# A change to a kernel

A Trainium2 kernel in raw Bass. Each change is traced through the code before it is run; then its result is given, and at the end why.

## The inputs

From the reference program:

~~~python
kernel_name = 'mk_conv_preact_d2_conv_nchw128_r4_5c31e9'
~~~

The reference program's inputs, by name, type and shape:

~~~text
x: float32 [4, 32, 64, 64]
L0_conv_conv_a_w: float32 [16, 32, 3, 3]
L0_conv_conv_a_b: float32 [16]
L0_conv_conv_b_w: float32 [16, 32, 3, 3]
L0_conv_conv_b_b: float32 [16]
L0_conv_bn_a_gamma: float32 [16]
L0_conv_bn_a_beta: float32 [16]
L0_conv_bn_a_mean: float32 [16]
L0_conv_bn_a_var: float32 [16]
L0_conv_bn_b_gamma: float32 [16]
L0_conv_bn_b_beta: float32 [16]
L0_conv_bn_b_mean: float32 [16]
L0_conv_bn_b_var: float32 [16]
L0_conv_att_a_w: float32 [1, 18, 1, 1]
L0_conv_att_a_b: float32 [1]
L0_conv_att_b_w: float32 [1, 18, 1, 1]
L0_conv_att_b_b: float32 [1]
L0_conv_att_bn_a_gamma: float32 [1]
L0_conv_att_bn_a_beta: float32 [1]
L0_conv_att_bn_a_mean: float32 [1]
L0_conv_att_bn_a_var: float32 [1]
L0_conv_att_bn_b_gamma: float32 [1]
L0_conv_att_bn_b_beta: float32 [1]
L0_conv_att_bn_b_mean: float32 [1]
L0_conv_att_bn_b_var: float32 [1]
L0_conv_attn_a_w: float32 [1, 4, 3, 3]
L0_conv_attn_b_w: float32 [1, 4, 3, 3]
L0_conv_scale1: float32 []
L0_conv_scale2: float32 []
L1_conv_offset_w: float32 [18, 32, 3, 3]
L1_conv_offset_b: float32 [18]
L1_conv_mod_w: float32 [9, 32, 3, 3]
L1_conv_mod_b: float32 [9]
L1_conv_weight: float32 [32, 32, 3, 3]
L1_conv_bias: float32 [32]
L1_conv_gamma: float32 [32]
L1_conv_beta: float32 [32]
~~~

## The kernel

This version passes the check below. Parts that the changes do not touch are left out, as marked.

~~~python
import concourse.bass as bass
from concourse import mybir
from contextlib import ExitStack
import numpy as np
B, C, H, W = 4, 32, 64, 64
NPIX = H * W
KK = 9
BR = C // 2
P128 = B * C
PAD_T = 2
XR, XC = H + 6, W + 2
AR = H + 2
CH_ROWS = 8
NCH = H // CH_ROWS
HH = H // 2
NQ = HH // CH_ROWS
NT = B * HH
NOFF = 27
NCOL = B * NOFF
ATT_ROWS = KK * B * 2
POS_ROWS = KK * 4
MAP_ROWS = ATT_ROWS + POS_ROWS
IMLEN = H * AR
NPART = 3
NXP = NPART * B
SELK = NXP * 2 + 2
KW = KK * C
G3 = 3 * C
GW = KK * G3
STEPS = 4
ZPIECE = 10
ZLEAD = 6
ZSLOTS = HH + ZLEAD
SYNC_TAPS = 6
MAP_PARTS = ((0, 4, 5), (4, 6, 7), (6, 8, 8))
BR_EPS, ATT_EPS, GN_EPS, BN_EPS = 1e-3, 1e-5, 1e-5, 1e-5
BANK = 512
CREDIT = 4
V_CB, V_GAMMA, V_BETA, V_MEAN, V_VAR, V_ATTW, V_SCALE, V_DBIAS, V_DGAMMA, V_DBETA = range(10)
A_WGH, A_WGW, A_B, A_GAMMA, A_BETA, A_MEAN, A_VAR = range(7)
def conv_deform_kernel(nc, d, scratch, out):
    f32 = mybir.dt.float32
    bf16 = mybir.dt.bfloat16
    ALU = mybir.AluOpType
    ACT = mybir.ActivationFunctionType
    AX = mybir.AxisListType
    ds = bass.ds
    ctx = ExitStack()
    with ctx:
        def sb(name, shape, dt=f32):
            return ctx.enter_context(nc.sbuf_tensor(name, shape, dt))
        def sem(name):
            return ctx.enter_context(nc.semaphore(name))
        x_sb = sb("x_sb", [P128, NPIX])
        xpad = sb("xpad", [P128, XR, XC])
        wz = sb("wz", [P128, B, KW])
# ... lines 57 to 72 left out
        hy = sb("hy", [P128, 3, HH * B * KK])
        wzp = sb("wzp", [P128, 2, KW], bf16)
        dist = sb("dist", [P128, 2, KK * W])
        hx = sb("hx", [P128, 2, KK, 2 * W])
        prod = sb("prod", [P128, 2, GW])
        reach = sb("reach", [P128, HH * B])
        reach_c = sb("reach_c", [P128, 2])
        reach_i = sb("reach_i", [1, NT], mybir.dt.int32)
        far_code = sb("far_code", [1, 2, 2 * NT])
        tile_code = sb("tile_code", [1, NT])
        next_far = sb("next_far", [1, NT + 1], mybir.dt.int32)
        far_r = sb("far_r", [P128, 1])
        far_w = sb("far_w", [P128, KK])
        far_u = sb("far_u", [P128, KK])
        far_s = sb("far_s", [P128, C])
        zreg = sb("zreg", [P128, ZSLOTS, KW])
        preg = sb("preg", [P128, KK * HH * W], bf16)
        areg = sb("areg", [P128, NPIX])
        wreg = sb("wreg", [P128, NPIX // 2])
        sreg = sb("sreg", [P128, 4 * 3 * 2 * W + KK * NCOL])
        w0 = wreg[:, 0:KK * P128].rearrange("p (k m) -> p k m", k=KK)
        blkm = wreg[0:MAP_ROWS, KK * P128:(KK + 2) * P128].rearrange("p (s m) -> p s m", s=2)
        mapw = wreg[0:MAP_ROWS, (KK + 2) * P128:(KK + 3) * P128]
        tpart = wreg[:, :].bitcast(bf16)
        far_x = wreg[:, 0:3 * P128].rearrange("p (k m) -> p k m", k=3)
        far_z = wreg[:, 3 * P128:3 * P128 + KW]
        far_p = wreg[:, 3 * P128 + KW:3 * P128 + 2 * KW]
        stage = sreg[:, 0:12 * P128].rearrange("p (s x n) -> p s x n", s=4, x=3)
        woff = sreg[:, 12 * P128:12 * P128 + KK * NCOL].rearrange("p (k n) -> p k n", k=KK)
        xs_sb = sreg[:, 0:ZSLOTS * P128 // 2].bitcast(bf16)
        z_sb = zreg
        zflat = zreg[:, :, :].rearrange("p a n -> p (a n)")
        attpad = zflat[0:B * 2, 0:AR * AR]
        im2col = zflat[0:MAP_ROWS, AR * AR:AR * AR + IMLEN]
        wz_rep = zflat[:, AR * AR + IMLEN:AR * AR + IMLEN + KW]
        wz_rest = zflat[:, AR * AR + IMLEN + KW:AR * AR + IMLEN + 2 * KW]
        wz_parts = zflat[:, AR * AR + IMLEN + 2 * KW:AR * AR + IMLEN + 3 * KW + KW // 2].bitcast(bf16)\
            .rearrange("p (q n) -> p q n", q=3)
        xparts = zflat[:, ZSLOTS * KW - NPART * ZSLOTS * W:ZSLOTS * KW].bitcast(bf16)\
# ... lines 112 to 122 left out
        ps = ctx.enter_context(nc.psum_tensor("ps", [P128, 8 * BANK], f32))
# ... lines 124 to 178 left out
        zrow_saved = sem("zrow_saved")
# ... lines 180 to 203 left out
        far_staged = sem("far_staged")
        far_zmade = sem("far_zmade")
        far_zsaved = sem("far_zsaved")
        far_made = sem("far_made")
        far_used = sem("far_used")
        far_turns = sem("far_turns")
        offv = offs[:, :, :].rearrange("p y (b j k) -> p y b j k", b=B, j=3)
        oy_v, ox_v, mod_v = (offv[:, :, :, j, :] for j in range(3))
        def per_tile(ap):
            return ap.rearrange("p (y b k) -> p y b k", y=HH, b=B)
        dist_ps = ps[:, 0:KK * W]
        TAPS = (range(0, BANK // G3), range(BANK // G3, KK))
        def g_ps(u, h):
            at = (2 + 2 * u + h) * BANK
            return ps[:, at:at + len(TAPS[h]) * G3].rearrange("p (k r o) -> p k r o", r=3, o=C)
        tp_ps = ps[0:NPART * B * KK, 4 * BANK:5 * BANK].bitcast(bf16)
        far_ps = ps[:, 2 * BANK:2 * BANK + KW]
        def z_ps(u):
            return ps[:, (6 + u) * BANK:(6 + u) * BANK + KW]
        def pair(row):
            return xpad[:, ds(row, 2, step=HH), :]
        def col(i, n=P128):
            return small[0:n, i:i + 1]
        MV, RSTD, BS, BB, MV2, RSTD2, MVB, SQ, MEANB, DB, VARB, SC, SH, T0, T1 = \
            0, 2, 3, 4, 5, 7, 8, 10, 11, 12, 13, 14, 15, 16, 17
        ROOT_IN, ROOT_OUT, ROOT_TMP = 40, 44, 48
        PX_DMAS = 2 * KK
        NLATE = 2 * B + 5
        LOADS = [(q * CH_ROWS + (ZLEAD if q else 0), (q + 1) * CH_ROWS + ZLEAD) for q in range(NQ)]
        PIECES = [(q * ZPIECE, min((q + 1) * ZPIECE, ZSLOTS)) for q in range(NQ)]
        NORM1 = NCH // 2 + 1
        block = ctx.enter_context(nc.Block())
        FAR = H + 2
        FAR1 = 128
        def far_rows(eng, tile, turn):
            tiles, turns, code = (eng.alloc_register(n) for n in ("far_tiles", "far_turn", "far_code"))
            eng.reg_mov(tiles, 0)
            eng.reg_mov(turns, 0)
            eng.reg_load(code, next_far[0:1, 0:1])
            with eng.While(lambda: eng.snap(code, min_val=0, max_val=NT * FAR1) < NT * FAR1):
                now = eng.snap(code, min_val=0, max_val=NT * FAR1 - 1)
                t = eng.snap(now // FAR1, min_val=0, max_val=NT - 1)
                reach_t = eng.snap(now % FAR1, min_val=1, max_val=FAR)
                y, b = eng.snap(t // B, min_val=0, max_val=HH - 1), eng.snap(t % B, min_val=0, max_val=B - 1)
                tile(b, y, eng.snap(tiles, min_val=0, max_val=NT))
                eng.reg_add(tiles, tiles, 1)
                with eng.Fori(1, reach_t + 1) as e:
                    n = eng.snap(turns, min_val=0, max_val=2 * NT * FAR)
                    for i, sign in enumerate((1, -1)):
                        turn(b, y, e + 1, sign, n + i)
                    eng.reg_add(turns, turns, 2)
                eng.reg_load(code, next_far[0:1, ds(t + 1, 1)])
        @block.sync
        def _(sync):
            for q in range(4):
                n = NPIX // 4
                sync.dma_start(x_sb[:, q * n:(q + 1) * n], d["x"][:, q * n:(q + 1) * n])\
                    .then_inc(x_loaded[q], 16)
            sync.wait_ge(w0_zeroed, 1)
            for b in range(B):
                s = slice(b * C, (b + 1) * C)
                sync.dma_start(w0[s, :, s], d["w0"]).then_inc(w0_loaded, 16)
            sync.dma_start(im2col[ATT_ROWS:MAP_ROWS, :], d["pos"]).then_inc(pos_loaded, 16)
            for i in range(4):
                sync.dma_start(wz_rep[i * C:(i + 1) * C, :], d["wz"]).then_inc(wz_loaded, 16)
            sync.wait_ge(zeroed, 2)
            for b in range(B):
                s = slice(b * C, (b + 1) * C)
                sync.dma_start(woff[s, :, b * NOFF:(b + 1) * NOFF], d["woff"]).then_inc(late_loaded, 16)
                sync.dma_start(wz[s, b, :], d["wz"]).then_inc(late_loaded, 16)
            sync.dma_start(offb[:, :], d["offb"]).then_inc(late_loaded, 16)
            sync.dma_start(avg4[:, :], d["avg4"]).then_inc(late_loaded, 16)
# ... lines 276 to 278 left out
            for i, (c0, c1, saved) in enumerate(MAP_PARTS):
                sync.wait_ge(att_saved, saved + CREDIT)
                n0, n1 = c0 * CH_ROWS * AR, min(c1 * CH_ROWS * AR, IMLEN - 2)
                for t in range(KK if i < 2 else SYNC_TAPS):
                    o = (t // 3) * AR + t % 3
                    sync.dma_start(im2col[t * B * 2:(t + 1) * B * 2, n0:n1],
                                   attpad[:, o + n0:o + n1]).then_inc(im2col_ready[i], 16)
            sync.wait_ge(sig_used, NCH + CREDIT)
            sync.dma_start(px[SELK - 2:SELK, :, :], d["prow"].bitcast(bf16)).then_inc(px_ready, 16)
            def store_parts(q):
                sync.wait_ge(xparts_ready, 2 * (q + 1))
                for b in range(B):
                    sync.dma_start(scratch.rearrange("(b q c) f -> b c q f", b=B, q=NPART)
                                   [b, :, :, PIECES[q][0] * P128:PIECES[q][1] * P128],
                                   xparts[b * C:(b + 1) * C, :, PIECES[q][0] * P128:PIECES[q][1] * P128])\
                        .then_inc(xparts_stored, 16)
            def load_piece(b, q):
                f0, f1 = LOADS[q][0] * P128, LOADS[q][1] * P128
                rows = scratch.rearrange("(b r) f -> b r f", b=B)[ds(b, 1), :, f0:f1]\
                    .rearrange("b r f -> (b r) f")
                sync.dma_start(xs_sb[0:NPART * C, f0:f1], rows).then_inc(xs_loaded, 16)
                sync.dma_start(xs_sb[NPART * C:P128, f0:f1], rows[0:C, :]).then_inc(xs_loaded, 16)
            def regroup_offsets(q):
                n = CH_ROWS * W
                sync.wait_ge(px_ready, 16 * (1 + q * PX_DMAS))
                sync.wait_ge(tp_saved, q + 1 + CREDIT)
                for g in range(2):
                    for k in range(KK):
                        sync.dma_start(px[g * NXP:(g + 1) * NXP, k, q * n:(q + 1) * n],
                                       tpart[k * NXP:(k + 1) * NXP,
                                             g * HH * W + q * n:g * HH * W + (q + 1) * n])\
                            .then_inc(px_ready, 16)
            for q in range(NQ - 2):
                store_parts(q)
                regroup_offsets(q)
            store_parts(NQ - 2)
            sync.wait_ge(off_ready, HH + CREDIT)
            sync.wait_ge(xparts_stored, 16 * B * (NQ - 1))
            load_piece(0, 0)
            store_parts(NQ - 1)
            for q in range(NQ - 2, NQ):
                regroup_offsets(q)
            sync.wait_ge(xparts_stored, 16 * B * NQ)
            for q in range(1, NQ):
                sync.wait_ge(xs_loaded, 32 * q)
                load_piece(0, q)
            with sync.Fori(1, B) as b:
                for q in range(NQ):
# ... lines 327 to 337 left out
        def _(pool):
            pool.memset(w0[:, :, :], 0.0).then_inc(w0_zeroed, 1)
            pool.memset(xpad[:, :, :], 0.0).then_inc(xpad_zeroed, 1)
            pool.memset(woff[:, :, :], 0.0).then_inc(zeroed, 1)
            pool.memset(wz[:, :, :], 0.0).then_inc(zeroed, 1)
            pool.memset(attpad, 0.0).then_inc(attpad_zeroed, 1)
            pool.memset(hx[:, :, :, :], 0.0).then_inc(hx_zeroed, 1)
            c0, c1, saved = MAP_PARTS[2]
            pool.wait_ge(att_saved, saved + CREDIT)
            n0, n1 = c0 * CH_ROWS * AR, min(c1 * CH_ROWS * AR, IMLEN - 2)
            for t in range(SYNC_TAPS, KK):
                o = (t // 3) * AR + t % 3
                pool.dma_start(im2col[t * B * 2:(t + 1) * B * 2, n0:n1],
                               attpad[:, o + n0:o + n1]).then_inc(im2col_rest, 16)
            def stage_row(slot, row):
                for dx in range(3):
                    pool.tensor_copy(stage[:, slot, dx, :].rearrange("p (g x) -> p g x", g=2),
                                     pair(row)[:, :, dx:dx + W]).then_inc(row_staged, 1)
            pool.wait_ge(norm2, 2)
            for row in (2, 3, 4):
                pool.wait_ge(off_ready, row - 2 + CREDIT)
                stage_row(row % 4, row + PAD_T)
            pool.wait_ge(norm2, 4)
            with pool.Fori(1, HH // 4) as iy:
                y = iy * 4
                for u in range(4):
                    pool.wait_ge(off_ready, y + (u - 1 + CREDIT))
                    pool.sem_inc(pool_turns, 1)
                    stage_row((u + 1) % 4, y + (u + 1 + PAD_T))
            far_row = pool.alloc_register("far_row")
            def far_stage(b, y, row, sign, n):
                pool.wait_ge(far_zmade, n + CREDIT)
                pool.sem_inc(pool_turns, 1)
                for ky in range(3):
                    for g in range(2):
                        at = y + (g * HH + ky - 1 + PAD_T) + (row if sign > 0 else row * -1)
                        pool.reg_alu(far_row, at + FAR, FAR + PAD_T - 1, ALU.max)
                        pool.reg_alu(far_row, far_row, FAR + PAD_T + H, ALU.min)
                        pool.reg_alu(far_row, far_row, FAR, ALU.subtract)
                        r = pool.snap(far_row, min_val=PAD_T - 1, max_val=PAD_T + H)
                        pool.tensor_copy(far_x[:, ky, g * W:(g + 1) * W],
                                         xpad[:, ds(r, 1), 1:1 + W].rearrange("p a x -> p (a x)"))\
                            .then_inc(far_staged, 1)
            pool.wait_ge(reach_ready, 2)
            pool.wait_ge(px_ready, 16 * (1 + NQ * PX_DMAS))
            far_rows(pool, lambda b, y, n: None, far_stage)
        @block.tensor
        def _(pe):
            pe.wait_ge(norm1, 1)
            pe.wait_ge(w0_loaded, 16 * B)
            def conv_chunk(c, u):
                for t in range(KK):
                    rows = xpad[:, ds(c * CH_ROWS + (PAD_T - 1 + t // 3), CH_ROWS), t % 3:t % 3 + W]
                    mm = pe.matmul(ps[:, u * BANK:(u + 1) * BANK], w0[:, t, :], rows,
                                   start=t == 0, stop=t == KK - 1)
                mm.then_inc(conv_ready, 1)
            def att_chunk(c, u):
                pe.wait_ge(f_ready, c + (1 + CREDIT))
                pe.wait_ge(att_saved, c + (CREDIT - 1))
                pe.matmul(ps[0:B * 2, (2 + u) * BANK:(3 + u) * BANK], attw[:, :],
                          f_sb[:, ds(c * BANK, BANK)], start=True, stop=True).then_inc(att_ready, 1)
            def map_chunk(c, u):
                pe.wait_ge(sig_ready, c + (CREDIT - 1))
                rows = im2col[:, ds(c * (CH_ROWS * AR), CH_ROWS * AR)]\
                    .rearrange("p (r x) -> p r x", x=AR)[:, :, 0:W]
                pe.matmul(ps[:, (4 + u) * BANK:(5 + u) * BANK], mapw[:, :], rows,
                          start=True, stop=True).then_inc(map_ready, 1)
            conv_chunk(0, 0)
            pe.wait_ge(attw_ready, 1)
            with pe.Fori(0, NCH // 2 - 1) as ic:
                c = ic * 2
                for u in range(2):
                    if u == 0:
                        pe.wait_ge(norm1, ic + 2)
                    pe.wait_ge(f_ready, c + (u + CREDIT))
                    conv_chunk(c + (u + 1), 1 - u)
                    att_chunk(c + u, u)
# ... lines 415 to 420 left out
            pe.wait_ge(norm1, NORM1)
            pe.wait_ge(f_ready, NCH - 2 + CREDIT)
            conv_chunk(NCH - 1, 1)
            att_chunk(NCH - 1, 1)
            for i in (1, 2):
                pe.wait_ge(im2col_ready[i], 16 * (KK if i < 2 else SYNC_TAPS))
                if i == 2:
                    pe.wait_ge(im2col_rest, 16 * (KK - SYNC_TAPS))
# ... lines 429 to 431 left out
            def distance(b, y, bank=0):
                w = sel[:, ds(b, 1), :].rearrange("p a n -> p (a n)")
                first = BANK // W
                for k0, k1 in ((first, KK), (0, first)):
                    mm = pe.matmul(ps[:, bank * BANK + k0 * W:bank * BANK + k1 * W], w,
                                   px[:, k0:k1, ds(y * W, W)], start=True, stop=True)
                mm.then_inc(dist_made, 1)
            def conv_quarter(q, between=None):
                for u in range(CH_ROWS):
                    if between and u == 4:
                        between()
                    rows = q * (3 * CH_ROWS) + u * 3
                    pe.wait_ge(off_saved, q * CH_ROWS + (u - 4 + CREDIT + 1))
                    for t in range(KK):
                        if t == 2 * KK // 3 and not (isinstance(rows, int) and rows == 0):
                            pe.wait_ge(row_staged, rows)
                        mm = pe.matmul(ps[:, (u % 4) * BANK:(u % 4) * BANK + NCOL],
                                       stage[:, (u + t // 3 - 1) % 4, t % 3, :],
                                       woff[:, t, :], start=t == 0, stop=t == KK - 1)
                    mm.then_inc(off_ready, 1)
            def parts_quarter(q):
                pe.wait_ge(parts_ready, q + 1)
                pe.wait_ge(tp_saved, q + CREDIT)
                for i in range(CH_ROWS):
                    mm = pe.transpose(tp_ps[:, i * P128:(i + 1) * P128],
                                      parts[:, ds(q * CH_ROWS + i, 1), :, :, :]
                                      .rearrange("p y k q b -> p (y k q b)"), identh[:, :])
                mm.then_inc(tp_ready, 1)
            pe.wait_ge(first_staged, 9)
            conv_quarter(0)
# ... lines 462 to 466 left out
            def second():
                pe.wait_ge(dist_ready, 2)
                distance(0, 1, 6)
# ... lines 470 to 472 left out
            pe.wait_ge(dist_ready, 3)
            pe.transpose(ps[:, 6 * BANK:6 * BANK + P128], reach[:, :], identf[:, :]).then_inc(reach_t, 1)
            parts_quarter(NQ - 1)
            pe.wait_ge(reach_col, 1)
            pe.matmul(ps[0:1, 7 * BANK:7 * BANK + P128], reach_c[:, 1:2], identf[:, :],
                      start=True, stop=True).then_inc(reach_row, 1)
            pe.wait_ge(reach_read, 1)
            def z_row(n, u):
                for i in range(2):
                    mm = pe.matmul(z_ps(u), xs_sb[:, ds(n * P128, P128)], wzp[:, i, :],
                                   start=i == 0, stop=i == 1)
                return mm
            pe.wait_ge(wzp_ready, 4)
            with pe.Fori(0, B) as b:
                pe.wait_ge(xs_loaded, b * (32 * NQ) + 32)
                pe.wait_ge(zrow_saved, b * HH + CREDIT)
                for j in range(ZLEAD):
                    if j >= 2:
                        pe.wait_ge(lead_saved, b * ZLEAD + (j - 1))
                    z_row(j, j % 2).then_inc(lead_made, 1)
                with pe.Fori(0, NQ) as q:
# ... lines 494 to 496 left out
                    with pe.Fori(q * (CH_ROWS // STEPS), (q + 1) * (CH_ROWS // STEPS)) as iy:
# ... lines 498 to 502 left out
                        for i in range(STEPS):
                            u = i % 2
                            pe.wait_ge(dist_ready, turn[i])
                            if i + 2 < STEPS:
                                distance(b, y + (i + 2))
                            else:
                                distance(b4, y4 + (i + 2 - STEPS))
                            pe.wait_ge(zrow_saved, turn[i])
                            z_row(y + (ZLEAD + i), u).then_inc(zrow_made, 1)
                            pe.wait_ge(hx_ready, turn[i])
                            pe.wait_ge(g_used, turn[i])
                            for h in range(2):
                                for j, k in enumerate(TAPS[h]):
                                    mm = pe.matmul(g_ps(u, h)[:, j, :, :], hx[:, u, k, :],
                                                   z_sb[:, ds(y + (i + k // 3), 3), k * C:(k + 1) * C],
                                                   start=True, stop=True)
                            mm.then_inc(g_ready, 1)
            def far_tile(b, y, n):
                pe.wait_ge(dist_ready, n + (NT + 3))
                distance(b, y)
            def far_turn(b, y, row, sign, n):
                pe.wait_ge(far_staged, n * 6 + 6)
                for ky in range(3):
                    s = slice(ky * 3 * C, (ky + 1) * 3 * C)
                    mm = pe.matmul(z_ps(0)[:, s], far_x[:, ky, :],
                                   wz[:, ds(b, 1), s], start=True, stop=True)
                mm.then_inc(far_zmade, 1)
                pe.wait_ge(far_zsaved, n + 1)
                pe.wait_ge(far_used, n + CREDIT)
                for k in range(KK):
                    mm = pe.matmul(far_ps[:, k * C:(k + 1) * C], hx[:, 0, k, :],
                                   far_z[:, k * C:(k + 1) * C], start=True, stop=True)
                mm.then_inc(far_made, 1)
            pe.wait_ge(acc_ready, NT)
            pe.wait_ge(px_ready, 16 * (1 + NQ * PX_DMAS))
            far_rows(pe, far_tile, far_turn)
            pe.wait_ge(acc_final, 1)
            pe.wait_ge(dist_ready, NT + 3)
            for c in range(NCH):
                if c >= 2:
                    pe.wait_ge(outt_saved, c - 1)
                for i in range(4):
                    mm = pe.transpose(ps[:, (c % 2) * BANK + i * P128:(c % 2) * BANK + (i + 1) * P128],
                                      acc[:, 4 * c + i, :, :].rearrange("p b o -> p (b o)"), identf[:, :])
                mm.then_inc(outt_made, 1)
            pe.wait_ge(bst_ready, 1)
            pe.matmul(ps[:, 2 * BANK:2 * BANK + 1], avg4[:, :], col(MVB), start=True, stop=True)\
# ... lines 550 to 554 left out
        def _(act):
# ... lines 556 to 564 left out
            def root(i, n=P128, w=1):
                act.wait_ge(root_in, i + 1)
                act.activation(small[0:n, ROOT_OUT:ROOT_OUT + w], small[0:n, ROOT_IN:ROOT_IN + w],
                               ACT.Sqrt).then_inc(root_done, 1)
# ... lines 569 to 573 left out
            def save_branches(c, u):
                act.wait_ge(conv_ready, c + 1)
                act.activation(f_sb[:, ds(c * BANK, BANK)], ps[:, u * BANK:(u + 1) * BANK],
                               ACT.Identity, bias=col(BB), scale=col(BS)).then_inc(f_ready, 1)
            def sigmoid_map(c, u):
                act.wait_ge(map_ready, c + 1)
                act.wait_ge(sig_used, c + (CREDIT - 1))
                act.activation(sig[:, u, :], ps[:, (4 + u) * BANK:(5 + u) * BANK], ACT.Sigmoid)\
                    .then_inc(sig_ready, 1)
# ... lines 583 to 595 left out
            def distance(u, bank=0):
                act.activation(dist[:, u, :], ps[:, bank * BANK:bank * BANK + KK * W], ACT.Abs)\
                    .then_inc(dist_ready, 1)
            def weights(u):
                for g in range(2):
                    s = slice(g * W, (g + 1) * W)
                    relu = act.activation(hx[s, u, :, s],
                                          dist[s, u, :].rearrange("p (k x) -> p k x", k=KK),
                                          ACT.Relu, bias=rbias[s, 0:1], scale=-1.0)
                relu.then_inc(hx_ready, 1)
            def offsets(q):
                rows = ds(q * CH_ROWS, CH_ROWS)
                act.wait_ge(off_saved, q * CH_ROWS + (CH_ROWS + CREDIT))
                act.activation(mod_v[:, rows], mod_v[:, rows], ACT.Sigmoid).then_inc(mod_ready, 1)
                for r in range(3):
                    act.activation(per_tile(hy[:, r, :])[:, rows], oy_v[:, rows], ACT.Abs,
                                   bias=rbias[:, r:r + 1]).then_inc(hya_ready, 1)
            def save_parts(q):
                rows = ds(q * CH_ROWS, CH_ROWS)
                act.wait_ge(tp_ready, q + 1)
                dst = tpart[0:NPART * B * KK, :].rearrange("p (g y x) -> p g y x", g=2, x=W)
                act.activation(dst[:, :, rows, :], tp_ps.rearrange("p (y g x) -> p g y x", y=CH_ROWS, g=2),
                               ACT.Copy).then_inc(tp_saved, 1)
            offsets(0)
            with act.Fori(1, NQ - 1) as q:
# ... lines 621 to 632 left out
            with act.Fori(0, B) as b:
                act.wait_ge(xparts_stored, 16 * B * (NQ - 1))
                for j in range(ZLEAD):
                    act.wait_ge(lead_made, b * ZLEAD + (j + 1))
                    act.activation(z_sb[:, j, :], z_ps(j % 2), ACT.Copy).then_inc(lead_saved, 1)
                with act.Fori(0, NQ) as q:
                    act.wait_ge(xparts_stored, (q + (NQ - 1)) // NQ * (16 * B) + 16 * B * (NQ - 1))
                    with act.Fori(q * (CH_ROWS // STEPS), (q + 1) * (CH_ROWS // STEPS)) as iy:
# ... lines 641 to 643 left out
                        for i in range(STEPS):
                            u = i % 2
                            act.wait_ge(hx_ready, turn[i])
                            act.wait_ge(dist_made, turn[i])
                            distance(u)
                            act.wait_ge(dist_ready, turn[i])
                            act.wait_ge(g_ready, turn[i])
                            weights(1 - u)
                            act.wait_ge(zrow_made, turn[i])
                            act.activation(z_sb[:, ds(y + (ZLEAD + i), 1), :], z_ps(u), ACT.Copy)\
                                .then_inc(zrow_saved, 1)
            def far_tile(b, y, n):
                act.wait_ge(dist_made, n + (NT + 3))
                act.wait_ge(hx_ready, n + (NT + 3))
                act.activation(dist[:, 0, :], dist_ps, ACT.Abs).then_inc(dist_ready, 1)
                act.wait_ge(dist_ready, n + (NT + 4))
                for g in range(2):
                    s = slice(g * W, (g + 1) * W)
                    relu = act.activation(hx[s, 0, :, s],
                                          dist[s, 0, :].rearrange("p (k x) -> p k x", k=KK),
                                          ACT.Relu, bias=rbias[s, 0:1], scale=-1.0)
                relu.then_inc(hx_ready, 1)
            def far_turn(b, y, row, sign, n):
                act.wait_ge(far_zmade, n + (1 + CREDIT))
                act.activation(far_z[:, :], z_ps(0), ACT.Copy).then_inc(far_zsaved, 1)
            act.wait_ge(reach_ready, 2)
            far_rows(act, far_tile, far_turn)
            act.activation(warm[:, 5:6], warm[:, 0:1], ACT.Sqrt).then_inc(warmed, 1)
            for c in range(NCH):
                act.wait_ge(outt_made, c + 1)
                dst = out_t.rearrange("p (g y x) -> p g y x", g=2, x=W)
                act.activation(dst[:, :, 4 * c:4 * c + 4, :],
                               ps[:, (c % 2) * BANK:(c % 2 + 1) * BANK]
                               .rearrange("p (y g x) -> p g y x", y=4, g=2),
                               ACT.Identity, bias=vec[:, V_DBIAS:V_DBIAS + 1]).then_inc(outt_saved, 1)
            root(4)
            act.wait_ge(bnc_ready, 1)
# ... lines 681 to 684 left out
        def _(vector):
            links = 0
            roots = 0
            def chain(ins):
                nonlocal links
                links += 1
                ins.then_inc(vchain, 1)
                vector.wait_ge(vchain, links)
            def rstd(dst, var, eps):
                nonlocal roots
                n, w = dst.shape
                v, r, t = (small[0:n, i:i + w] for i in (ROOT_IN, ROOT_OUT, ROOT_TMP))
                vector.tensor_scalar(v, var, eps, None, ALU.add).then_inc(root_in, 1)
                roots += 1
                vector.wait_ge(root_done, roots)
                chain(vector.reciprocal(dst, r))
                chain(vector.tensor_tensor(t, dst, dst, ALU.mult))
                chain(vector.scalar_tensor_tensor(t, t, -0.5, v, ALU.mult, ALU.mult))
                chain(vector.scalar_tensor_tensor(dst, t, 1.5, dst, ALU.add, ALU.mult))
# ... lines 704 to 722 left out
            for r0, r1 in zip(ends[:-1], ends[1:]):
                vector.tensor_scalar(inner[:, r0:r1, :], x3[:, r0:r1, :], col(MV), col(RSTD),
                                     ALU.subtract, ALU.mult).then_inc(norm1, 1)
            vector.wait_ge(params_loaded, 32)
            p_ = lambda i: vec[:, i:i + 1]
# ... lines 728 to 735 left out
            R = MAP_ROWS
# ... lines 737 to 739 left out
            M_ATT, M_GH, M_GW, M_PR, M_ONE = (rowm[:, i:i + 1] for i in range(5))
# ... lines 741 to 768 left out
            def save_att(c, u):
                vector.wait_ge(att_ready, c + 1)
                vector.tensor_copy(att3[:, ds(c * CH_ROWS + 1, CH_ROWS), 1:1 + W],
                                   ps[0:B * 2, (2 + u) * BANK:(3 + u) * BANK]
                                   .rearrange("p (r x) -> p r x", x=W)).then_inc(att_saved, 1)
# ... lines 774 to 810 left out
            def link(ins, q, n):
                ins.then_inc(quarter_link, 1)
                vector.wait_ge(quarter_link, q * links_q + (n + 1))
            def split_rows(q, step):
# ... lines 815 to 821 left out
                for g in range(2):
                    if step == 0:
                        vector.tensor_copy(dst[0][:, g], src[g]).then_inc(split, 1)
                    elif step == 1:
                        vector.tensor_tensor(rest[:, g], src[g], dst[0][:, g], ALU.subtract).then_inc(split, 1)
                    elif step == 2:
                        vector.tensor_copy(dst[1][:, g], rest[:, g]).then_inc(split, 1)
                    else:
                        vector.tensor_tensor(dst[2][:, g], rest[:, g], dst[1][:, g],
                                             ALU.subtract).then_inc(xparts_ready, 1)
            def offsets(q):
                y = q * CH_ROWS
                for u in range(CH_ROWS):
                    vector.wait_ge(off_ready, y + (u + 1 + CREDIT))
                    vector.tensor_tensor(offs[:, ds(y + u, 1), :],
                                         ps[:, (u % 4) * BANK:(u % 4) * BANK + NCOL],
                                         offb[:, :], ALU.add).then_inc(off_saved, 1)
                    if u % 2 == 0:
                        split_rows(q, u // 2)
                vector.wait_ge(off_saved, y + (CH_ROWS + CREDIT))
                rows = ds(y, CH_ROWS)
                vector.tensor_reduce(reach[:, :].rearrange("p (y b) -> p y b", b=B)[:, rows],
                                     oy_v[:, rows], AX.X, ALU.max,
                                     apply_absolute_value=True).then_inc(reach_in, 1)
                rest = hyt[:, 0:CH_ROWS * B * KK].rearrange("p (y b k) -> p y b k", y=CH_ROWS, b=B)
                part = [parts[:, rows, :, i, :].rearrange("p y k b -> p y b k") for i in range(NPART)]
                link(vector.tensor_copy(part[0], ox_v[:, rows]), q, 0)
                link(vector.tensor_tensor(rest, ox_v[:, rows], part[0], ALU.subtract), q, 1)
                link(vector.tensor_copy(part[1], rest), q, 2)
                vector.tensor_tensor(part[2], rest, part[1], ALU.subtract).then_inc(parts_ready, 1)
            def vertical_weights(q):
                rows = ds(q * CH_ROWS, CH_ROWS)
                vector.wait_ge(mod_ready, q + 1)
                for r in range(3):
                    hyr = per_tile(hy[:, r, :])[:, rows]
                    vector.wait_ge(hya_ready, q * 3 + (r + 1))
                    link(vector.tensor_scalar(hyr, hyr, -1.0, 0.0, ALU.add, ALU.min), q, 3 + r)
                    vector.scalar_tensor_tensor(hyr, hyr, -2.0, mod_v[:, rows], ALU.mult, ALU.mult)\
                        .then_inc(hy_ready, 1)
# ... lines 861 to 870 left out
            vector.wait_ge(reach_row, 1)
            vector.tensor_copy(reach_i[:, :], ps[0:1, 7 * BANK:7 * BANK + P128]).then_inc(reach_read, 1)
            vertical_weights(NQ - 1)
            vector.wait_ge(reach_read, 1)
# ... lines 875 to 882 left out
            for i in range(7):
                a_, b_ = far_code[:, i % 2, :], far_code[:, 1 - i % 2, :]
                chain(vector.tensor_tensor(b_[:, 0:NT], a_[:, 0:NT], a_[:, 1 << i:NT + (1 << i)], ALU.min))
            vector.tensor_copy(next_far[:, :], far_code[:, 1, 0:NT + 1]).then_inc(reach_ready, 2)
            vector.wait_ge(hy_ready, NQ * 3)
            with vector.Fori(0, B) as b:
                with vector.Fori(0, HH // 2) as iy:
                    y = iy * 2
                    for u in range(2):
# ... lines 892 to 894 left out
                        vector.wait_ge(g_ready, b * HH + y + (u + 1 + 3))
                        pv = prod[:, u, :].rearrange("p (k r o) -> p k r o", k=KK, r=3)
                        for h in range(2):
                            k0, k1 = TAPS[h][0], TAPS[h][-1] + 1
                            mul = vector.tensor_tensor(pv[:, k0:k1], g_ps(u, h), wv[:, k0:k1], ALU.mult)
                        mul.then_inc(g_used, 1)
                        vector.wait_ge(g_used, b * HH + y + (u + 1 + CREDIT))
                        vector.tensor_reduce(acc[:, ds(y + u, 1), ds(b, 1), :],
                                             prod[:, u, :].rearrange("p (n o) -> p o n", o=C),
                                             AX.X, ALU.add).then_inc(acc_ready, 1)
            def far_tile(b, y, n):
                vector.memset(far_r[:, :], 1.0).then_inc(far_turns, 1)
            def far_turn(b, y, row, sign, n):
                oy = offs[:, ds(y, 1), ds(b * NOFF, KK)].rearrange("p a k -> p (a k)")
                mod = offs[:, ds(y, 1), ds(b * NOFF + 2 * KK, KK)].rearrange("p a k -> p (a k)")
                if sign > 0:
                    vector.drain()
                    vector.tensor_scalar(far_r[:, :], far_r[:, :], 1.0, None, ALU.add)
                vector.drain()
                vector.tensor_scalar(far_w[:, :], oy, far_r[:, :], 2.0,
                                     ALU.subtract if sign > 0 else ALU.add, ALU.mult)
                vector.drain()
                vector.tensor_scalar(far_u[:, :], far_w[:, :], -1.0, -2.0, ALU.mult, ALU.add)
                vector.drain()
                vector.scalar_tensor_tensor(far_w[:, :], far_w[:, :], -2.0, far_u[:, :],
                                            ALU.add, ALU.max)
                vector.drain()
                vector.scalar_tensor_tensor(far_w[:, :], far_w[:, :], 0.0, mod, ALU.min, ALU.mult)
                vector.drain()
                vector.wait_ge(far_made, n + 1)
                vector.tensor_tensor(far_p[:, :].rearrange("p (k o) -> p k o", o=C),
                                     far_ps.rearrange("p (k o) -> p k o", o=C),
                                     far_w[:, :].unsqueeze(2).to_broadcast([P128, KK, C]),
                                     ALU.mult).then_inc(far_used, 1)
                vector.drain()
                vector.tensor_reduce(far_s[:, :], far_p[:, :].rearrange("p (k o) -> p o k", o=C),
                                     AX.X, ALU.add)
                vector.drain()
                here = acc[:, ds(y, 1), ds(b, 1), :].rearrange("p a c o -> p (a c o)")
                vector.tensor_tensor(here, here, far_s[:, :], ALU.subtract)
                vector.drain()
            vector.wait_ge(reach_ready, 2)
            vector.wait_ge(acc_ready, NT)
            far_rows(vector, far_tile, far_turn)
            vector.drain().then_inc(acc_final, 1)
            ot = out_t.rearrange("p (g y x) -> p g y x", g=2, x=W)
            for c in range(NCH):
                vector.wait_ge(outt_saved, c + 1)
# ... lines 943 to 957 left out
            chain(vector.tensor_tensor(col(T0), col(MEANB), col(SC), ALU.mult))
            vector.tensor_tensor(col(SH), p_(V_DBETA), col(T0), ALU.subtract).then_inc(bnc_ready, 1)
            for c in range(NCH):
                s = slice(c * BANK, (c + 1) * BANK)
# ... lines 962 to 964 left out
def _lay_out(i):
# ... lines 966 to 969 left out
    def bf(v):
        return (np.ascontiguousarray(v, f).view(np.uint32) >> 16).astype(np.uint16)
    d = {"x": a["x"].reshape(P128, NPIX)}
    taps = lambda w: np.ascontiguousarray(w.reshape(w.shape[0], w.shape[1], KK))
    both = lambda n: np.concatenate([L0(n.replace("?", "a")), L0(n.replace("?", "b"))])
# ... lines 975 to 980 left out
    d["vec"] = np.tile(np.stack(cols, 1), (B, 1))
    ow, ob = L1("offset_w"), L1("offset_b")
    d["woff"] = taps(np.concatenate([ow[0::2], ow[1::2], L1("mod_w")])).transpose(1, 2, 0)
    d["offb"] = np.tile(np.concatenate([ob[0::2], ob[1::2], L1("mod_b")]), (P128, B))
    d["wz"] = taps(L1("weight")).transpose(1, 2, 0).reshape(C, KW)
# ... lines 986 to 988 left out
    d["attp"] = np.tile(np.array(per, f).T[None], (MAP_ROWS, 1, 1))
    tap = np.concatenate([np.repeat(np.arange(KK), B * 2), np.repeat(np.arange(KK), 4)])
    chan = np.concatenate([np.zeros(ATT_ROWS, int), np.tile([1, 2, 3, 0], KK)])
    attn = np.stack([taps(L0("attn_a_w"))[0], taps(L0("attn_b_w"))[0]])
    d["attt"] = np.stack([attn[:, 0, tap], attn[:, chan, tap]]).transpose(2, 0, 1)
    kind = np.concatenate([np.zeros(ATT_ROWS, int), np.tile([1, 2, 3, 4], KK)])
# ... lines 995 to 997 left out
    rb = np.concatenate([np.tile(np.repeat(np.arange(B), 2), KK), np.full(POS_ROWS, -1)])
    rbr = np.concatenate([np.tile([0, 1], KK * B), np.full(POS_ROWS, -1)])
# ... lines 1000 to 1031 left out
def kernel(**inputs):
# ... lines 1033 to 1037 left out
    for name, v in data.items():
        arrays[f"in_{name}"] = v
        aps[name] = nc.dram_tensor(f"in_{name}", v.shape, mybir.dt.from_np(v.dtype),
                                   kind="ExternalInput").ap()
    out = nc.dram_tensor("out", (P128, NPIX), mybir.dt.float32, kind="ExternalOutput").ap()
    scratch = nc.dram_tensor("scratch", (B * NPART * C, ZSLOTS * P128), mybir.dt.bfloat16).ap()
# ... lines 1044 to 1047 left out
~~~

## The check

Each version is built for the chip and then run in the instruction-level simulator with its race detector on. The run must end, and the outputs must be finite and agree with the reference within bounds. A version can fail by a data race, a semaphore race, a deadlock, NaN or inf, wrong values, a read of memory that it has not written, or a refusal by the build. The simulator fills memory that was never written with NaN and refuses most reads of bytes that still belong to an earlier tile.

## Change 1, to the kernel above

~~~diff
--- before.py
+++ after.py
@@ -82,8 +82,8 @@
         tile_code = sb("tile_code", [1, NT])
         next_far = sb("next_far", [1, NT + 1], mybir.dt.int32)
         far_r = sb("far_r", [P128, 1])
-        far_w = sb("far_w", [P128, KK])
-        far_u = sb("far_u", [P128, KK])
+        far_w = sb("far_w", [P128, KK, 2])
+        far_u = sb("far_u", [P128, KK, 2])
         far_s = sb("far_s", [P128, C])
         zreg = sb("zreg", [P128, ZSLOTS, KW])
         preg = sb("preg", [P128, KK * HH * W], bf16)
@@ -94,9 +94,9 @@
         blkm = wreg[0:MAP_ROWS, KK * P128:(KK + 2) * P128].rearrange("p (s m) -> p s m", s=2)
         mapw = wreg[0:MAP_ROWS, (KK + 2) * P128:(KK + 3) * P128]
         tpart = wreg[:, :].bitcast(bf16)
-        far_x = wreg[:, 0:3 * P128].rearrange("p (k m) -> p k m", k=3)
-        far_z = wreg[:, 3 * P128:3 * P128 + KW]
-        far_p = wreg[:, 3 * P128 + KW:3 * P128 + 2 * KW]
+        far_x = wreg[:, 0:6 * P128].rearrange("p (i k m) -> p i k m", i=2, k=3)
+        far_z = wreg[:, 6 * P128:6 * P128 + 2 * KW].rearrange("p (i k o) -> p k i o", i=2, k=KK)
+        far_p = wreg[:, 6 * P128 + 2 * KW:6 * P128 + 4 * KW].rearrange("p (k i o) -> p k i o", k=KK, i=2)
         stage = sreg[:, 0:12 * P128].rearrange("p (s x n) -> p s x n", s=4, x=3)
         woff = sreg[:, 12 * P128:12 * P128 + KK * NCOL].rearrange("p (k n) -> p k n", k=KK)
         xs_sb = sreg[:, 0:ZSLOTS * P128 // 2].bitcast(bf16)
@@ -217,7 +217,8 @@
             at = (2 + 2 * u + h) * BANK
             return ps[:, at:at + len(TAPS[h]) * G3].rearrange("p (k r o) -> p k r o", r=3, o=C)
         tp_ps = ps[0:NPART * B * KK, 4 * BANK:5 * BANK].bitcast(bf16)
-        far_ps = ps[:, 2 * BANK:2 * BANK + KW]
+        far_ps = [ps[:, (2 + h) * BANK:(2 + h) * BANK + len(TAPS[h]) * 2 * C]
+                  .rearrange("p (k i o) -> p k i o", i=2, o=C) for h in range(2)]
         def z_ps(u):
             return ps[:, (6 + u) * BANK:(6 + u) * BANK + KW]
         def pair(row):
@@ -248,10 +249,8 @@
                 tile(b, y, eng.snap(tiles, min_val=0, max_val=NT))
                 eng.reg_add(tiles, tiles, 1)
                 with eng.Fori(1, reach_t + 1) as e:
-                    n = eng.snap(turns, min_val=0, max_val=2 * NT * FAR)
-                    for i, sign in enumerate((1, -1)):
-                        turn(b, y, e + 1, sign, n + i)
-                    eng.reg_add(turns, turns, 2)
+                    turn(b, y, e + 1, eng.snap(turns, min_val=0, max_val=NT * FAR))
+                    eng.reg_add(turns, turns, 1)
                 eng.reg_load(code, next_far[0:1, ds(t + 1, 1)])
         @block.sync
         def _(sync):
@@ -308,10 +307,10 @@
                                        tpart[k * NXP:(k + 1) * NXP,
                                              g * HH * W + q * n:g * HH * W + (q + 1) * n])\
                             .then_inc(px_ready, 16)
+            store_parts(0)
             for q in range(NQ - 2):
-                store_parts(q)
+                store_parts(q + 1)
                 regroup_offsets(q)
-            store_parts(NQ - 2)
             sync.wait_ge(off_ready, HH + CREDIT)
             sync.wait_ge(xparts_stored, 16 * B * (NQ - 1))
             load_piece(0, 0)
@@ -365,19 +364,20 @@
                     pool.sem_inc(pool_turns, 1)
                     stage_row((u + 1) % 4, y + (u + 1 + PAD_T))
             far_row = pool.alloc_register("far_row")
-            def far_stage(b, y, row, sign, n):
+            def far_stage(b, y, row, n):
                 pool.wait_ge(far_zmade, n + CREDIT)
                 pool.sem_inc(pool_turns, 1)
-                for ky in range(3):
-                    for g in range(2):
-                        at = y + (g * HH + ky - 1 + PAD_T) + (row if sign > 0 else row * -1)
-                        pool.reg_alu(far_row, at + FAR, FAR + PAD_T - 1, ALU.max)
-                        pool.reg_alu(far_row, far_row, FAR + PAD_T + H, ALU.min)
-                        pool.reg_alu(far_row, far_row, FAR, ALU.subtract)
-                        r = pool.snap(far_row, min_val=PAD_T - 1, max_val=PAD_T + H)
-                        pool.tensor_copy(far_x[:, ky, g * W:(g + 1) * W],
-                                         xpad[:, ds(r, 1), 1:1 + W].rearrange("p a x -> p (a x)"))\
-                            .then_inc(far_staged, 1)
+                for i in range(2):
+                    for ky in range(3):
+                        for g in range(2):
+                            at = y + (g * HH + ky - 1 + PAD_T) + (row * -1 if i else row)
+                            pool.reg_alu(far_row, at + FAR, FAR + PAD_T - 1, ALU.max)
+                            pool.reg_alu(far_row, far_row, FAR + PAD_T + H, ALU.min)
+                            pool.reg_alu(far_row, far_row, FAR, ALU.subtract)
+                            r = pool.snap(far_row, min_val=PAD_T - 1, max_val=PAD_T + H)
+                            pool.tensor_copy(far_x[:, i, ky, g * W:(g + 1) * W],
+                                             xpad[:, ds(r, 1), 1:1 + W].rearrange("p a x -> p (a x)"))\
+                                .then_inc(far_staged, 1)
             pool.wait_ge(reach_ready, 2)
             pool.wait_ge(px_ready, 16 * (1 + NQ * PX_DMAS))
             far_rows(pool, lambda b, y, n: None, far_stage)
@@ -520,18 +520,20 @@
             def far_tile(b, y, n):
                 pe.wait_ge(dist_ready, n + (NT + 3))
                 distance(b, y)
-            def far_turn(b, y, row, sign, n):
-                pe.wait_ge(far_staged, n * 6 + 6)
-                for ky in range(3):
-                    s = slice(ky * 3 * C, (ky + 1) * 3 * C)
-                    mm = pe.matmul(z_ps(0)[:, s], far_x[:, ky, :],
-                                   wz[:, ds(b, 1), s], start=True, stop=True)
+            def far_turn(b, y, row, n):
+                pe.wait_ge(far_staged, n * 12 + 12)
+                for i in range(2):
+                    for ky in range(3):
+                        s = slice(ky * 3 * C, (ky + 1) * 3 * C)
+                        mm = pe.matmul(z_ps(i)[:, s], far_x[:, i, ky, :],
+                                       wz[:, ds(b, 1), s], start=True, stop=True)
                 mm.then_inc(far_zmade, 1)
                 pe.wait_ge(far_zsaved, n + 1)
                 pe.wait_ge(far_used, n + CREDIT)
-                for k in range(KK):
-                    mm = pe.matmul(far_ps[:, k * C:(k + 1) * C], hx[:, 0, k, :],
-                                   far_z[:, k * C:(k + 1) * C], start=True, stop=True)
+                for h in range(2):
+                    for j, k in enumerate(TAPS[h]):
+                        mm = pe.matmul(far_ps[h][:, j, :, :], hx[:, 0, k, :], far_z[:, k, :, :],
+                                       start=True, stop=True)
                 mm.then_inc(far_made, 1)
             pe.wait_ge(acc_ready, NT)
             pe.wait_ge(px_ready, 16 * (1 + NQ * PX_DMAS))
@@ -663,9 +665,12 @@
                                           dist[s, 0, :].rearrange("p (k x) -> p k x", k=KK),
                                           ACT.Relu, bias=rbias[s, 0:1], scale=-1.0)
                 relu.then_inc(hx_ready, 1)
-            def far_turn(b, y, row, sign, n):
+            def far_turn(b, y, row, n):
                 act.wait_ge(far_zmade, n + (1 + CREDIT))
-                act.activation(far_z[:, :], z_ps(0), ACT.Copy).then_inc(far_zsaved, 1)
+                for i in range(2):
+                    save = act.activation(far_z[:, :, i, :],
+                                          z_ps(i).rearrange("p (k o) -> p k o", k=KK), ACT.Copy)
+                save.then_inc(far_zsaved, 1)
             act.wait_ge(reach_ready, 2)
             far_rows(act, far_tile, far_turn)
             act.activation(warm[:, 5:6], warm[:, 0:1], ACT.Sqrt).then_inc(warmed, 1)
@@ -904,30 +909,34 @@
                                              AX.X, ALU.add).then_inc(acc_ready, 1)
             def far_tile(b, y, n):
                 vector.memset(far_r[:, :], 1.0).then_inc(far_turns, 1)
-            def far_turn(b, y, row, sign, n):
+            def far_turn(b, y, row, n):
                 oy = offs[:, ds(y, 1), ds(b * NOFF, KK)].rearrange("p a k -> p (a k)")
                 mod = offs[:, ds(y, 1), ds(b * NOFF + 2 * KK, KK)].rearrange("p a k -> p (a k)")
-                if sign > 0:
-                    vector.drain()
-                    vector.tensor_scalar(far_r[:, :], far_r[:, :], 1.0, None, ALU.add)
                 vector.drain()
-                vector.tensor_scalar(far_w[:, :], oy, far_r[:, :], 2.0,
-                                     ALU.subtract if sign > 0 else ALU.add, ALU.mult)
+                vector.tensor_scalar(far_r[:, :], far_r[:, :], 1.0, None, ALU.add)
                 vector.drain()
-                vector.tensor_scalar(far_u[:, :], far_w[:, :], -1.0, -2.0, ALU.mult, ALU.add)
+                for i in range(2):
+                    vector.tensor_scalar(far_w[:, :, i], oy, far_r[:, :], 2.0,
+                                         ALU.add if i else ALU.subtract, ALU.mult)
                 vector.drain()
-                vector.scalar_tensor_tensor(far_w[:, :], far_w[:, :], -2.0, far_u[:, :],
+                vector.tensor_scalar(far_u[:, :, :], far_w[:, :, :], -1.0, -2.0, ALU.mult, ALU.add)
+                vector.drain()
+                vector.scalar_tensor_tensor(far_w[:, :, :], far_w[:, :, :], -2.0, far_u[:, :, :],
                                             ALU.add, ALU.max)
                 vector.drain()
-                vector.scalar_tensor_tensor(far_w[:, :], far_w[:, :], 0.0, mod, ALU.min, ALU.mult)
+                vector.scalar_tensor_tensor(far_w[:, :, :], far_w[:, :, :], 0.0,
+                                            mod.unsqueeze(2).to_broadcast([P128, KK, 2]),
+                                            ALU.min, ALU.mult)
                 vector.drain()
                 vector.wait_ge(far_made, n + 1)
-                vector.tensor_tensor(far_p[:, :].rearrange("p (k o) -> p k o", o=C),
-                                     far_ps.rearrange("p (k o) -> p k o", o=C),
-                                     far_w[:, :].unsqueeze(2).to_broadcast([P128, KK, C]),
-                                     ALU.mult).then_inc(far_used, 1)
+                for h in range(2):
+                    k0, k1 = TAPS[h][0], TAPS[h][-1] + 1
+                    mul = vector.tensor_tensor(far_p[:, k0:k1], far_ps[h],
+                                               far_w[:, k0:k1, :].unsqueeze(3)
+                                               .to_broadcast([P128, k1 - k0, 2, C]), ALU.mult)
+                mul.then_inc(far_used, 1)
                 vector.drain()
-                vector.tensor_reduce(far_s[:, :], far_p[:, :].rearrange("p (k o) -> p o k", o=C),
+                vector.tensor_reduce(far_s[:, :], far_p.rearrange("p k i o -> p o (k i)"),
                                      AX.X, ALU.add)
                 vector.drain()
                 here = acc[:, ds(y, 1), ds(b, 1), :].rearrange("p a c o -> p (a c o)")
~~~

### Trace

1. The diff, in order.
- `far_w`, `far_u`: `[P128, KK]` becomes `[P128, KK, 2]`.
- `far_x`, `far_z`, `far_p`: doubled views inside `wreg`.
- `far_ps`: one view of bank 2 becomes a list on banks 2 and 3.
- `far_rows`: one `turn` per `e` instead of two; `turns` goes up by 1.
- sync: `store_parts(q + 1)` moves ahead of `regroup_offsets(q)`.
- pool `far_stage`: 12 copies per turn, `far_staged` +12.
- PE `far_turn`: waits `n * 12 + 12`; writes `z_ps(0)` and `z_ps(1)` (banks 6 and 7), then `far_ps[h]`.
- ACT `far_turn`: two copies, `far_zsaved` on the second.
- vector `far_turn`: both signs per instruction, two multiplies, one reduce.

2. Space in `wreg`. It is `NPIX // 2` = 2048 fp32 wide. `far_x` takes 0:768, `far_z` 768:1344, `far_p` 1344:1920. The views do not overlap and fit. The same bytes held `tpart`, which the regroup DMAs read. Pool and PE wait for `px_ready` at `16 * (1 + NQ * PX_DMAS)` first; ACT follows `far_zmade`, vector follows `far_made`. All new columns are therefore written after the last regroup landed.

3. Shapes. `BANK // G3` = 512 // 96 = 5, so `TAPS` has 5 and 4 taps. `far_ps[0]` is 5*2*32 = 320 columns of bank 2 and `far_ps[1]` is 256 of bank 3. Each matmul writes `[P, 2, 32]`, 64 columns, from `far_z[:, k, :, :]` with a step of 288 between the signs. Multiply operands are `[P, 5, 2, 32]` and `[P, 4, 2, 32]`, three free dims with one PSUM input, as with `pv`. In `far_p`, k steps 64 and i steps 32, so `(k i)` merges. These operands are consistent, and every element of `far_p` is written before the reduce.

4. Does the sync move create a cycle? NQ = 4. The order is now store 0, store 1, regroup 0, store 2, regroup 1, then `off_ready` and `load_piece`. Store 2 needs `xparts_ready` 6, from quarter 2 on vector. Printed producers of that (`off_ready`, `off_saved`, `tp_saved`) do not wait for `px_ready`. PE lines 462 to 466 and 470 to 472, where the first distances stand, are left out. The printed `second()` waits only for `dist_ready`. Counts at every `xparts_stored` wait are unchanged: 192 after three stores, 256 after four. No cycle appears in the printed lines.

5. Turn counters. At n = 0 Pool meets `far_zmade >= CREDIT` from the credit, stages 12 rows, and PE waits for 12. At n = 1 Pool waits for turn 0's `far_zmade`, so `far_x` is free; PE waits for 24. A last turn N-1 waits for 12N, and all 12N have been made. ACT waits for n + 5, which is one increment per turn plus the credit of 4. PE waits for `far_zsaved` n + 1 and `far_used` n + 4, so `far_z` and `far_ps` are free at each reuse. The increment stands on the last instruction of each pair; TensorE completes matmuls in order and the Trainium skill, page "PSUM — Partial Sum Buffer", gives ScalarE and VectorE strict FIFO queues. The counting holds.

6. Vector hazards. `far_r` add, drain, two `far_w` halves, drain, `far_u`, drain, and so on to the `far_s` subtraction and its drain. The two halves write disjoint elements and the two multiplies write disjoint taps. The drain that stood under `sign > 0` is now taken every turn, and `far_r` is advanced once per turn, as before once per pair. Values match the former arithmetic: subtract for i = 0, add for i = 1, and Pool's `row` and `row * -1` have the same order.

7. Bank 3 for `far_ps[1]`. Its last earlier user is `g_ps(0, 1)`, read by vector before the reduce that makes `acc_ready`. PE waits `pe.wait_ge(acc_ready, NT)`, which closes it.

8. Bank 7 for `z_ps(1)`. Who used it last, and is that access finished before the first far turn? In the main loop each iteration makes a z row: `z_row(y + (ZLEAD + i), u)`, u = i % 2. For the last tile, 127 (i = 3), u = 1 and row 37 goes to bank 7. ACT's last iteration runs `distance(u)`, `weights(1 - u)`, then `wait_ge(zrow_made, turn[i])` and the copy out of `z_ps(u)`, which increments `zrow_saved`.

9. What does PE wait for before writing bank 7 in far turn 0? `acc_ready >= 128`, `px_ready`, `dist_ready >= 131` and `far_staged >= 12`.
- `dist_ready`: the waits for 2 and 3 before the loop leave it at 3; 128 main distances bring it to 131. The 131st increment is ACT's `distance` in its last iteration, which stands before that iteration's copy of bank 7.
- `acc_ready`: the last product needs the hat weights of tile 127. Two distances precede the loop, so ACT iteration t makes tile t+2's distance and, through `weights(1 - u)`, tile t+1's weights. Tile 127's weights come from iteration 126. Row 37 is not needed either: tile 31 of an image reads rows up to 31 + 2 + 2 = 35.
- `far_staged`: Pool's first turn waits `reach_ready`, `px_ready` and a credit, nothing from ACT's last copy.

10. Does another wait carry it? `zrow_saved` is waited for inside the loop, with lag, and at the start of the next b; no such wait follows the last b. ACT's own `far_tile` stands after the copy, but PE's first tile waits for 131, not the 132 that it makes; PE's `far_zsaved` wait comes after the bank 7 writes. So the ACT read of bank 7 and PE's write there are unordered.

11. Was bank 6 subject to the same? Its last copy is row 36, in ACT's iteration i = 2, ahead of the distance that makes 131. The FIFO queue plus that semaphore orders it. The former far turn used bank 6 only, so the gap is new.

12. Reach of the fault: it needs at least one far tile in the drawn inputs, whose `setup_inputs` continuation and `_lay_out` are not fully printed. In time the copy probably ends before `acc_ready` reaches 128, so values would likely stay right, yet an ordering check sees no edge. The forecast is a data race on bank 7 between ACT's last z copy and PE's first far matmul with i = 1; the other places close, and a pass remains possible if no tile is far.

Verdict before the run: it fails with a data race (chance of passing: 27 in 100).

### Result

The version failed with a data race.

~~~text
PsumBankConflict: PSUM bank conflict (core 0): PE WRITE(ps) and the earlier Activation READ(ps) both use PSUM bank 7, partitions 0-31, and nothing orders them: the earlier instruction is Activation instruction #591 and engine PE is only synchronized with Activation instructions through #588.
Prior Instruction I-2328 : ACT Activation out=[dt.float32@zreg_set:R[Activation_tmp_2326][[10944, 128], [1, 288]]] in=[dt.float32@ps_set+3584:[[4096, 128], [1, 288]], 0, 1, 0] func=ActivationFunctionType.Copy  update:S[zrow_saved]++1
Current Instruction I-1956 :  PE Matmult out=[dt.float32@ps_set+3584:[[4096, 128], [1, 96]]] in=[dt.float32@wz_set:R[PE_tmp_1939][[1152, 128], [1, 96]], dt.float32@wreg_set+384:[[2048, 128], [1, 128]]] start_tensor_calc=True stop_tensor_calc=True tile_size=(128, 128) tile_position=(0, 0) 
~~~

## Trying a fix

Step 10 found this fault. ACT #591 is the last z copy; #588 is the `distance` that takes `dist_ready` to 131, with two `Relu` writes between. Offset 3584 is bank 7, and `wreg` offset 384 shows the matmul with i = 1. PE needs a wait on `zrow_saved`.

~~~diff
--- before.py
+++ after.py
@@ -537,4 +537,5 @@
                 mm.then_inc(far_made, 1)
             pe.wait_ge(acc_ready, NT)
+            pe.wait_ge(zrow_saved, NT + CREDIT)
             pe.wait_ge(px_ready, 16 * (1 + NQ * PX_DMAS))
             far_rows(pe, far_tile, far_turn)
~~~

With the credit of 4, `zrow_saved` reaches 132 only at the last of the 128 copies, so the wait orders #591 before any far matmul. That copy needs only `zrow_made`, already issued by PE, so no cycle arises. Banks 2, 3 and 6 and the views of `wreg` close by the counts. The remaining risk is a second fault behind the first, in the far turns or in the left-out lines around the moved store. Chance of passing: 88 in 100.

The patched version passed the check.

The run confirms that the wait orders ACT's last bank 7 copy before the far matmuls; the patched version was not run on a chip. It cures the fault and keeps the whole change. The wait also holds PE's first far `distance`, on banks 0 and 1, until that copy is done. The credit of 4 rests on left-out lines. "That copy needs only `zrow_made`" is false: `hx_ready`, `dist_made`, `dist_ready` and `g_ready` are waited for ahead of it. ACT makes two of these itself and PE makes the other two ahead of the new wait, so the conclusion that no cycle arises stands.

## Why change 1 failed

The rule that decides the case is that two engines' accesses to one 32-partition quadrant of a PSUM bank need an ordered edge, and a count carries only the instructions up to the one that increments it. The message shows both: nothing orders the two accesses to bank 7, and PE is synchronized with ACT only through #588. The Trainium skill's PSUM page gives the hardware side: two engines in the same bank and quadrant at the same time raise a collision error.

Before the change the far turns used only bank 6 of the two z banks, and its last copy comes before the distance that PE awaits.

A chip would be harmed if the accesses overlapped. The intervening work makes that unlikely, and it was not run.

The trace in hindsight. Steps 9 and 10 decided it and hold: the 131st `dist_ready` stands before the last bank 7 copy, and no wait ahead of PE's bank 7 writes carries that copy to PE. Step 12's doubt whether any tile is far is settled, since a far matmul ran. Its remark that values would likely stay right remains not run. Step 4 rested on left-out lines 462 to 466 and 470 to 472; the patched version keeps the sync order and passed, so the check met no cycle there. The initial credits used in step 5 are also not printed. Step 5 gives a wrong reason for `far_z`: PE's waits for `far_zsaved` and `far_used` do not free it. ACT may overwrite it because it first waits for the next turn's `far_zmade`, which PE increments after its reads of `far_z`; the conclusion stands.

To carry over. When a later phase is widened onto a second PSUM bank, find the last access to that bank by each other engine in the earlier phase, read or write, and check that an awaited semaphore is incremented by that access, or by a later compute instruction or a drain of that engine, rather than by an earlier instruction on the same engine.
